# Transformer decoder layer: causal self-attention, quantised cross-attention, block-routed feed-forward

A Trainium2 kernel in raw Bass, and a series of changes to it. Each change is traced through the code, then its result is given.

`make_plan` builds one list of operations for four batches, and the tensor, scalar, vector and GpSimd engines each walk that list in order and run the part of each operation that falls to them, if any; the sync engine issues the loads. The tensor engine claims seven PSUM banks in rotation with `claim` and raises `filled` once for each bank use, and `where` gives the number of each use. The other engines wait with `wait_filled` for a bank and with `wait_for` on a per-buffer semaphore in `sig`, whose target is `b * PER[name] + i + 1`. On the vector engine `steps` hands out `do`, which adds 1 to a semaphore, and `done`, which waits for all the steps counted so far. Shared scratch such as `q_tmp`, `q_scale` and `q_int` serves the weight preparation in `prep` first and the cross-attention of each batch later.

## The inputs

The reference program's inputs, by name, type and shape:

~~~text
x: float32 [4, 256, 256]
ctx_2048: float32 [4, 256, 256]
mask_BxSxS2_ff0: float32 [4, 256, 256]
L0_attn_Wqkv: float32 [256, 2560]
L0_attn_Wo: float32 [2048, 256]
L0_xattn_wq: float32 [256, 256]
L0_xattn_bq: float32 [256]
L0_xattn_wk: float32 [256, 256]
L0_xattn_bk: float32 [256]
L0_xattn_wv: float32 [256, 256]
L0_xattn_bv: float32 [256]
L0_xattn_wo: float32 [256, 256]
L0_xattn_bo: float32 [256]
L0_ffn_Wr: float32 [16, 256]
L0_ffn_br: float32 [16]
L0_ffn_W1: float32 [1024, 256]
L0_ffn_W2: float32 [256, 1024]
~~~

## The kernel

This version passes the check below. Parts that the changes do not touch are left out, as marked.

~~~python
from contextlib import ExitStack
import ml_dtypes
import numpy as np
import concourse.bass as bass
from concourse import mybir
F32 = mybir.dt.float32
F32R = mybir.dt.float32r
BF16 = mybir.dt.bfloat16
ACT = mybir.ActivationFunctionType
ALU = mybir.AluOpType
AX_X = mybir.AxisListType.X
P = 128
B, T, C = 4, 256, 256
TT = T // P
CK = C // P
NH, NKV, HD = 16, 2, 128
PAIRS = NH // 2
QUADS = NH // 4
SCALE = 0.08838834764831845
SOFTCAP = 30.0
XH, XD = 16, C // 16
XPAIRS = XH // 2
XW = 2 * XD
NBLK, BLK, TOPK = 16, 64, 4
HID = NBLK * BLK
HT = HID // P
EPS_LN, EPS_Q, QMAX = 1e-5, 1e-8, 127.0
ROUND = 12582912.0
NBANK = 7
NEAR = 3
PIECES = 5
PW = (NH + 2 * NKV) * HD // PIECES
# ... lines 33 to 51 left out
def rest_ops(b):
    ops = [("ctx", b, 0), ("ctx", b, 1), ("quant_x", b, 0), *(("turn_k", b, i) for i in range(QUADS)),
           ("turn_x", b, 0), ("query", b, 0), ("turn_q", b, 0)]
    for hp in range(XPAIRS + 1):
        if hp < XPAIRS:
            ops.append(("xscore", b, hp))
        if hp % 2 == 0 and hp + 2 < XPAIRS:
            ops.append(("turn_q", b, hp // 2 + 1))
        if hp >= 1:
# ... lines 61 to 67 left out
def merge(first, second):
    out, j = [], 0
    for i, op in enumerate(first):
        out.append(op)
        until = (i + 1) * len(second) // len(first)
        out += second[j:until]
        j = until
    return out
def make_plan():
    plan = []
    for op in attention_ops(0):
        kind, _, i = op
        if kind == "rot" and i == 0:
            plan += [("piece", 0, 0), ("piece", 0, 1)]
        if kind == "rot" and i % 2 and i < PAIRS - 1:
            plan.append(("piece", 0, (i + 3) // 2))
        if kind == "proj" and i == 0:
            plan += [("prep", 0, 0), ("prep", 0, 1)]
        plan.append(op)
    for b in range(B - 1):
        plan += merge(attention_ops(b + 1), rest_ops(b))
    return plan + rest_ops(B - 1)
BANKS = {"rot": 1, "val": 1, "near": 1, "far": 1, "mix": 1, "turn": 1, "ctx": 1, "turn_x": 1, "query": 1,
         "turn_k": 1, "turn_q": 1, "xscore": 2, "turn_p": 1, "xmix": 1, "turn_o": 1, "turn_ox": 1,
         "outproj": 1, "turn_z": 1, "route": 1, "turn_r": 1, "turn_m": 1, "hidden": HT, "ffn": 1,
         "prep": 2}
PER = {"x_hi": 1, "x_lo": 1, "roped": 3 * (PAIRS + 1), "rotated": PAIRS + 1, "values": 1,
       "capped": PAIRS + QUADS, "expd": PAIRS + QUADS, "causal": PAIRS + QUADS, "attn_rec": NH,
# ... lines 96 to 101 left out
def build_decoder(nc, x, xT, ctxT, mask, wqkv, wo, wkvT, xwq, xwo, xbias, wrT, br, w1T, w2T,
                  cos, sin, ident, identb, pick, before, out):
    plan = make_plan()
    where = {}
    n_uses = 0
    for kind, b, i in plan:
        for k in range(BANKS.get(kind, 0)):
            where[kind, b, i, k] = n_uses
            n_uses += 1
    used = sorted(where, key=where.get)
    with ExitStack() as ctx:
        def sb(name, shape, dt=F32, parts=P):
            return ctx.enter_context(nc.sbuf_tensor(name, [parts, *shape], dt))
        def sem(name):
            return ctx.enter_context(nc.semaphore(name))
        banks = [ctx.enter_context(nc.psum_tensor(f"bank{i}", [P, 512], F32)) for i in range(NBANK)]
        acc = ctx.enter_context(nc.psum_tensor("acc", [P, TT, C], F32))
# ... lines 119 to 182 left out
        sig = {name: sem(name) for name in PER}
        filled = sem("filled")
        x_in, xtok_in, ctx_in, mask_in = sem("x_in"), sem("xtok_in"), sem("ctx_in"), sem("mask_in")
        piece_in = [sem(f"piece_in{i}") for i in range(PIECES)]
        tables_in, wkv_in, xw_in, xbias_in = sem("tables_in"), sem("wkv_in"), sem("xw_in"), sem("xbias_in")
        wo_in, ffn_in, route_in = sem("wo_in"), sem("ffn_in"), sem("route_in")
        piece_hi, piece_lo = sem("piece_hi"), sem("piece_lo")
        ones_set, bias_scaled = sem("ones_set"), sem("bias_scaled")
        quant_w, scale_diag, xw_T_done, xw_scale_done = (sem("quant_w"), sem("scale_diag"),
                                                         sem("xw_T_done"), sem("xw_scale_done"))
        def count(name, b, i=0):
            return b * PER[name] + i + 1
        def wait_for(eng, name, b, i=0):
            if b >= 0:
                eng.wait_ge(sig[name], count(name, b, i))
        def bank(kind, b, i=0, k=0):
            return banks[where[kind, b, i, k] % NBANK]
        def wait_filled(eng, kind, b, i=0, k=0):
            if b >= 0:
                eng.wait_ge(filled, where[kind, b, i, k] + 1)
        tiles = [(k, i) for k, b_, i in attention_ops(0) if k in ("near", "far")]
        tile_at = {t: n for n, t in enumerate(tiles)}
        def released(key):
# ... lines 206 to 216 left out
            }
            if kind == "prep":
                return (xw_T_done if k == 0 else xw_scale_done), i + 1
            name, n = table[kind]
# ... lines 221 to 223 left out
        def _(sp):
            rows = lambda a: a.rearrange("(k p) n -> p k n", p=P)
            order = [PIECES - 1, *range(PIECES - 1)]
            def load_x(b):
                if b >= 1:
                    wait_for(sp, "x_lo", b - 1)
                sp.dma_start(xT_s[:], rows(xT[b])).then_inc(x_in, 16)
            def load_tokens(b):
                wait_for(sp, "ln1", b - 1, 7)
                sp.dma_start(x_s[:], rows(x[b])).then_inc(xtok_in, 16)
            def load_context(b):
                wait_filled(sp, "ctx", b - 1, 1)
                sp.dma_start(ctx_s[:], rows(ctxT[b])).then_inc(ctx_in, 16)
            def load_mask(b):
                wait_for(sp, "xmasked", b - 1, 5 * XPAIRS - 2)
                sp.dma_start(mask_s[:], rows(mask[b])).then_inc(mask_in, 16)
# ... lines 240 to 251 left out
            for w, a in enumerate((xwq, xwo)):
                sp.dma_start((z, y1)[w][:], rows(a)).then_inc(xw_in, 16)
            sp.dma_start(bias_s[:].rearrange("p a c -> p (a c)"), xbias.partition_broadcast(P)).then_inc(xbias_in, 16)
            sp.dma_start(wkv_s[:], rows(wkvT)).then_inc(wkv_in, 16)
            load_context(0)
# ... lines 257 to 259 left out
            sp.dma_start(w2_s[:], rows(w2T)).then_inc(ffn_in, 16)
            sp.dma_start(wr_s[:], rows(wrT)).then_inc(route_in, 16)
            sp.dma_start(br_s[:], br).then_inc(route_in, 16)
            sp.dma_start(pick_s[:], pick).then_inc(route_in, 16)
            sp.dma_start(before_s[:].rearrange("p i j -> p (i j)"), before).then_inc(route_in, 16)
            for b in range(B):
                if b + 1 < B:
# ... lines 267 to 275 left out
        def _(pe):
            mm, transpose = nc.tensor.matmul, nc.tensor.transpose
            def claim(kind, b, i=0, k=0):
                n = where[kind, b, i, k]
                if n >= NBANK:
                    pe.wait_ge(*released(used[n - NBANK]))
                return banks[n % NBANK]
            def three_pass(ps, lhs, rhs, k, last):
                for n, (i, j) in enumerate(((0, 0), (0, 1), (1, 0))):
                    ins = mm(ps, lhs[i], rhs[j], start=(k == 0 and n == 0), stop=(last and n == 2))
                return ins
            def rot(b, i):
                ps = claim("rot", b, i)
                wait_for(pe, "x_lo", b)
                pe.wait_ge(piece_lo, 1 if i == 0 else 2 + (i - 1) // 2)
                for m in range(2):
                    c0 = (NH + m if i == 0 else 2 * i - 2 + m) * HD
                    for k in range(CK):
                        w = [a[:, k, c0:c0 + HD] for a in (wq_hi, wq_lo)]
                        ins = three_pass(ps[:, m * T:(m + 1) * T], w, [x_hi[:, k, :], x_lo[:, k, :]], k, k == CK - 1)
                ins.then_inc(filled, 1)
            def val(b):
                ps = claim("val", b)
                wait_for(pe, "x_lo", b)
                c0 = (NH + NKV) * HD
                for t in range(TT):
                    for k in range(CK):
                        xk = [a[:, k, t * P:(t + 1) * P] for a in (x_hi, x_lo)]
                        w = [a[:, k, c0:c0 + NKV * HD] for a in (wq_hi, wq_lo)]
                        ins = three_pass(ps[:, t * C:(t + 1) * C], xk, w, k, k == CK - 1)
                ins.then_inc(filled, 1)
            def near(b, j):
                ps = claim("near", b, j)
                wait_for(pe, "rotated", b, j + 1)
                mm(ps[:, :], k_T[:, j // 4, 0:P], q_T[:, j % 4].rearrange("p h q -> p (h q)"),
                   start=True, stop=True).then_inc(filled, 1)
            def far(b, i):
                ps = claim("far", b, i)
                wait_for(pe, "rotated", b, 2 * i + 2)
                s = (2 * i) % 4
                mm(ps[:].rearrange("p (h q) -> p h q", h=4), k_T[:, i // 2, P:T],
                   q_T[:, s:s + 2, :, P:T].rearrange("p a h q -> p (a h) q"),
                   start=True, stop=True).then_inc(filled, 1)
            def mix(b, i):
                j, t = divmod(i, 2)
                ps = claim("mix", b, i)
                wait_for(pe, "values", b)
                wait_for(pe, "causal", b, tile_at["near", j])
                if t:
                    wait_for(pe, "causal", b, tile_at["far", j // 2])
                if b == 0 and i == 0:
                    pe.wait_ge(ones_set, 5)
                for m in range(2):
                    o = ps[:, m * (HD + 1):(m + 1) * (HD + 1)]
                    ins = mm(o, p_near[:, j % NEAR, m, t * P:(t + 1) * P], v_s[:, 0, j // 4, :],
                             start=True, stop=(t == 0))
                    if t:
                        ins = mm(o, p_far[:, (j // 2) % 2, 2 * (j % 2) + m, :], v_s[:, 1, j // 4, :],
                                 start=False, stop=True)
                ins.then_inc(filled, 1)
            def turn(b, j):
                ps = claim("turn", b, j)
                wait_for(pe, "attn", b, 2 * j + 1)
                for m in range(2):
                    for t in range(TT):
                        ins = transpose(ps[:, m * T + t * P:m * T + (t + 1) * P], a_s[:, j % 2, t, m, :], ident_s[:])
                ins.then_inc(filled, 1)
            def proj(b, j):
                wait_for(pe, "attn_T", b, j)
                if j == 0:
                    wait_for(pe, "ln1", b - 1, 0)
                    if b == 0:
                        pe.wait_ge(wo_in, 16)
                for t in range(TT):
                    for m in range(2):
                        ins = mm(acc[:, t, :], a_T[:, j % 2, m, t * P:(t + 1) * P], wo_s[:, 2 * j + m, :],
                                 start=(j == 0 and t == 0 and m == 0), stop=(j == PAIRS - 1 and m == 1),
                                 skip_group_check=True)
                ins.then_inc(sig["projected"], 1)
            def prep(i):
                ps = claim("prep", 0, i, 0)[:].bitcast(BF16)
                pe.wait_ge(quant_w, 7 * (i + 1))
                for k in range(CK):
                    for o in range(CK):
                        ins = transpose(ps[:, k * C + o * P:k * C + (o + 1) * P], q_int[:, o, k * P:(k + 1) * P],
                                        identb_s[:])
                ins.then_inc(filled, 1)
                ps = claim("prep", 0, i, 1)
                pe.wait_ge(scale_diag, CK * (i + 1))
                if i == 0:
                    pe.wait_ge(ones_set, 5)
                for o in range(CK):
                    ins = mm(ps[:, o * P:(o + 1) * P], ones[:], q_tmp[:, o, 0:P], start=True, stop=True)
                ins.then_inc(filled, 1)
            def context(b, t):
                ps = claim("ctx", b, t)
                pe.wait_ge(ctx_in, 16 * (b + 1))
                pe.wait_ge(wkv_in, 16)
                for k in range(CK):
                    ins = mm(ps[:, :], ctx_s[:, k, t * P:(t + 1) * P], wkv_s[:, k, :], start=(k == 0), stop=(k == CK - 1))
                ins.then_inc(filled, 1)
            def turn_ints(kind, b, signal):
                ps = claim(kind, b)[:].bitcast(BF16)
                wait_for(pe, signal, b, 6)
                for k in range(CK):
                    for t in range(TT):
                        ins = transpose(ps[:, k * T + t * P:k * T + (t + 1) * P], q_int[:, t, k * P:(k + 1) * P],
                                        identb_s[:])
                ins.then_inc(filled, 1)
            def int_product(kind, b, signal, w):
                ps = claim(kind, b)
                wait_for(pe, signal, b)
                if b == 0:
                    pe.wait_ge(xw_T_done, w + 1)
                for t in range(TT):
                    for k in range(CK):
                        ins = mm(ps[:, t * C:(t + 1) * C], q_intT[:, k, t * P:(t + 1) * P], xw_T[:, w, k, :],
                                 start=(k == 0), stop=(k == CK - 1))
                ins.then_inc(filled, 1)
            def stack(kind, b, i):
                ps = claim(kind, b, i)
                if kind == "turn_k":
                    wait_for(pe, "kv", b, 7)
                else:
                    wait_for(pe, "query", b, 4)
                for m in range(2):
                    for t in range(TT):
                        a = parts[:, t, 4 * i + 2 * m:4 * i + 2 * m + 2].rearrange("p h l c -> p (h l c)")
                        ins = transpose(ps[:, m * T + t * P:m * T + (t + 1) * P], a.bitcast(F32), ident_s[:])
                ins.then_inc(filled, 1)
            def xscore(b, hp):
                ps = [claim("xscore", b, hp, m) for m in range(2)]
                wait_for(pe, "k_T", b, hp // 2)
                wait_for(pe, "q_T", b, hp // 2)
                s, m2 = (hp // 2) % 2, hp % 2
                for t in range(TT):
                    for m in range(2):
                        r = slice(64 * m, 64 * m + 64)
                        ins = mm(ps[m][:, t * T:(t + 1) * T], qS[r, s, m2, t * P:(t + 1) * P], kS[r, hp // 2, m2, :],
                                 start=True, stop=True)
                        if t == TT - 1:
                            ins.then_inc(filled, 1)
            def turn_p(b, h):
                ps = claim("turn_p", b, h)
                hp, m = divmod(h, 2)
                wait_for(pe, "xexp", b, 4 * hp + 2 * m + 1)
                for k in range(TT):
                    for t in range(TT):
                        ins = transpose(ps[:, k * T + t * P:k * T + (t + 1) * P],
                                        xs[:, hp % 2, 2 * m + t, k * P:(k + 1) * P], ident_s[:])
                ins.then_inc(filled, 1)
            def xmix(b, g):
                ps = claim("xmix", b, g)
                wait_for(pe, "probs_T_even", b, 2 * g + 1)
                wait_for(pe, "probs_T_odd", b, 2 * g + 1)
                wait_for(pe, "kv", b, 5)
                for k in range(TT):
                    for m in range(4):
                        ins = mm(ps[XW * m:XW * (m + 1), 0:T], xv_s[:, k, 4 * g + m, :], xp_T[:, m // 2, m % 2, k, :],
                                 start=(k == 0), stop=(k == TT - 1))
                ins.then_inc(filled, 1)
            def turn_o(b, t):
                ps = claim("turn_o", b, t)
                wait_for(pe, "xout", b, QUADS - 1)
                for g in range(QUADS):
                    ins = transpose(ps[:, g * P:(g + 1) * P], xo_T[:, g, t * P:(t + 1) * P], ident_s[:])
                ins.then_inc(filled, 1)
            def turn_z(b):
                ps = claim("turn_z", b)
                wait_for(pe, "ln2", b, 10)
                for k in range(CK):
                    for t in range(TT):
                        ins = transpose(ps[:, k * T + t * P:k * T + (t + 1) * P], z[:, t, k * P:(k + 1) * P], ident_s[:])
                ins.then_inc(filled, 1)
            def route(b):
                ps = claim("route", b)
                wait_for(pe, "z_T", b)
                if b == 0:
                    pe.wait_ge(route_in, 64)
                for k in range(CK):
                    ins = mm(ps[0:NBLK, 0:T], wr_s[:, k, :], z_T[:, k, :], start=(k == 0), stop=(k == CK - 1))
                ins.then_inc(filled, 1)
            def turn_r(b):
                ps = claim("turn_r", b)
                wait_for(pe, "logits", b)
                for t in range(TT):
                    ins = transpose(ps[:, t * NBLK:(t + 1) * NBLK], lg_T[:, t * P:(t + 1) * P],
                                    ident_s[0:NBLK, 0:NBLK])
                ins.then_inc(filled, 1)
            def turn_m(b):
                ps = claim("turn_m", b)[:].bitcast(BF16)
                wait_for(pe, "route", b, 10)
                for t in range(TT):
                    ins = transpose(ps[0:NBLK, t * P:(t + 1) * P], keep[:, t, :], identb_s[:])
                ins.then_inc(filled, 1)
            def hidden(b):
                if b == 0:
                    pe.wait_ge(ffn_in, 32)
                for i in range(HT // 2):
                    ps = claim("hidden", b, 0, 2 * i)
                    for m in range(2):
                        for k in range(CK):
                            ins = mm(ps[:, m * T:(m + 1) * T], w1_s[:, k, (2 * i + m) * P:(2 * i + m + 1) * P],
                                     z_T[:, k, :], start=(k == 0), stop=(k == CK - 1))
                    ins.then_inc(filled, 1)
                    ps = claim("hidden", b, 0, 2 * i + 1)
                    wait_for(pe, "mask_T", b)
                    for m in range(2):
                        ins = mm(ps[:, m * T:(m + 1) * T], pick_s[:, 2 * i + m, :], keep_T[:], start=True, stop=True)
                    ins.then_inc(filled, 1)
            def ffn(b):
                ps = claim("ffn", b)
                wait_for(pe, "masked", b, HT // 2 - 1)
                for t in range(TT):
                    for n in range(HT):
                        ins = mm(ps[:, t * C:(t + 1) * C], g_T[:, n, t * P:(t + 1) * P], w2_s[:, n, :],
                                 start=(n == 0), stop=(n == HT - 1))
                ins.then_inc(filled, 1)
            pe.wait_ge(tables_in, 64)
            for kind, b, i in plan:
                if kind == "rot":
                    rot(b, i)
                elif kind == "val":
                    val(b)
# ... lines 500 to 507 left out
                elif kind == "proj":
                    proj(b, i)
                elif kind == "prep":
                    prep(i)
                elif kind == "ctx":
                    context(b, i)
# ... lines 514 to 544 left out
        def _(act):
            activation, copy = nc.scalar.activation, nc.scalar.copy
            def evacuate(dst, src, kind, b, i, k, name):
                wait_filled(act, kind, b, i, k)
                copy(dst, src).then_inc(sig[name], 1)
            def split_piece(n):
                act.wait_ge(piece_in[n], 16)
                c = PIECES - 1 if n == 0 else n - 1
                copy(wq_hi[:, :, c * PW:(c + 1) * PW], stage[:, n % 3]).then_inc(piece_hi, 1)
            def split_x(b):
                act.wait_ge(x_in, 16 * (b + 1))
                wait_filled(act, "rot", b - 1, PAIRS)
                copy(x_hi[:], xT_s[:]).then_inc(sig["x_hi"], 1)
            def val(b):
                wait_filled(act, "val", b)
                wait_filled(act, "mix", b - 1, NH - 1)
                copy(v_s[:, :, :, 0:HD], bank("val", b)[:].rearrange("p (t g d) -> p t g d", t=TT, g=NKV))\
                    .then_inc(sig["values"], 1)
# ... lines 563 to 575 left out
            def turn(b, j):
                if j < 2:
                    wait_for(act, "projected", b - 1, PAIRS - 2 + j)
                else:
                    wait_for(act, "projected", b, j - 2)
                evacuate(a_T[:, j % 2].rearrange("p h q -> p (h q)"), bank("turn", b, j)[:], "turn", b, j, 0, "attn_T")
            def prep(i):
                act.wait_ge(filled, where["prep", 0, i, 0] + 1)
                copy(xw_T[:, i].rearrange("p k c -> p (k c)"), bank("prep", 0, i, 0)[:].bitcast(BF16)[:, 0:CK * C])\
                    .then_inc(xw_T_done, 1)
            def stack(kind, b, i, dst, slots, name):
                if i >= slots:
                    wait_filled(act, "xscore", b, 2 * (i - slots) + 1, 1)
                else:
                    wait_filled(act, "xscore", b - 1, 2 * (i - slots + QUADS) + 1, 1)
                evacuate(dst[:, i % slots].rearrange("p a q -> p (a q)"), bank(kind, b, i)[:], kind, b, i, 0, name)
            def xexp(b, hp):
                for n in range(4):
                    wait_for(act, "xmasked", b, 5 * hp + 4)
                    activation(xs[:, hp % 2, n, :], xs[:, hp % 2, n, :], ACT.Exp, bias=xneg[:, hp % 2, n:n + 1])\
                        .then_inc(sig["xexp"], 1)
            def turn_p(b, h):
                if h % 2 == 0:
                    g = h // 4
                    wait_filled(act, "xmix", b if g else b - 1, g - 1 if g else QUADS - 1)
                    evacuate(xp_T[:, (h // 2) % 2, 0].rearrange("p k q -> p (k q)"), bank("turn_p", b, h)[:],
                             "turn_p", b, h, 0, "probs_T_even")
            def route_exp(b):
                wait_for(act, "route", b, 1)
                activation(prob[:], r_in[:], ACT.Exp).then_inc(sig["route_exp"], 1)
            def hidden(b):
                wait_filled(act, "ffn", b - 1)
                for i in range(HT // 2):
                    wait_filled(act, "hidden", b, 0, 2 * i)
                    activation(g_T[:, 2 * i:2 * i + 2, :].rearrange("p t n -> p (t n)"),
                               bank("hidden", b, 0, 2 * i)[:], ACT.Gelu).then_inc(sig["gelu"], 1)
            for kind, b, i in plan:
# ... lines 613 to 620 left out
                elif kind == "turn":
                    turn(b, i)
                elif kind == "prep":
                    prep(i)
                elif kind == "turn_k":
                    stack(kind, b, i, kS, QUADS, "k_T")
# ... lines 627 to 655 left out
        def _(dve):
            v = nc.vector
            def steps(semaphore, base):
                n = [base]
                def do(ins):
                    ins.then_inc(semaphore, 1)
                    n[0] += 1
                def done():
                    dve.wait_ge(semaphore, n[0])
                return do, done
            def split_piece(n):
                dve.wait_ge(piece_hi, n + 1)
                c = PIECES - 1 if n == 0 else n - 1
                cols = slice(c * PW, (c + 1) * PW)
                v.tensor_tensor(wq_lo[:, :, cols], stage[:, n % 3], wq_hi[:, :, cols].bitcast(F32), ALU.subtract)\
                    .then_inc(piece_lo, 1)
            def split_x(b):
                wait_for(dve, "x_hi", b)
                v.tensor_tensor(x_lo[:], xT_s[:], x_hi[:].bitcast(F32), ALU.subtract).then_inc(sig["x_lo"], 1)
# ... lines 675 to 701 left out
                rec = a_rec[:, i % 2, :].unsqueeze(2)
                v.reciprocal(rec, ps[:, :, HD:HD + 1]).then_inc(sig["attn_rec"], 1)
                wait_for(dve, "attn_rec", b, i)
                v.tensor_tensor(a_s[:, j % 2, t], ps[:, :, 0:HD], rec.to_broadcast([P, 2, HD]), ALU.mult)\
                    .then_inc(sig["attn"], 1)
            def layer_norm(n, b, do, done, h, y):
                done()
                for t in range(TT):
                    do(v.bn_stats(stats[n][:, t, :], h[:, t, :]))
                done()
                for t in range(TT):
                    do(v.bn_aggr(moments[n][:, t, :], stats[n][:, t, :]))
                done()
                do(v.tensor_scalar(var_eps[n][:], moments[n][:, :, 1], EPS_LN, None, ALU.add))
                dve.wait_ge(sig[f"rstd{n + 1}"], b + 1)
                for t in range(TT):
                    do(v.tensor_scalar(y[:, t, :], h[:, t, :], moments[n][:, t, 0:1], rstd[n][:, t:t + 1],
                                       ALU.subtract, ALU.mult))
            def norm1(b):
                wait_for(dve, "projected", b, PAIRS - 1)
                dve.wait_ge(xtok_in, 16 * (b + 1))
                do, done = steps(sig["ln1"], b * PER["ln1"])
                do(v.tensor_tensor(x_s[:], acc[:], x_s[:], ALU.add))
                wait_for(dve, "ln2", b - 1, 3)
                layer_norm(0, b, do, done, x_s, y1)
            def quantise(src, do, done):
                do(v.tensor_reduce(q_amax[:], src[:], AX_X, ALU.max, apply_absolute_value=True))
                done()
                do(v.tensor_scalar(q_scale[:], q_amax[:], 1.0 / QMAX, EPS_Q, ALU.mult, ALU.max))
                done()
                do(v.reciprocal(q_rs[:], q_scale[:]))
                done()
                for t in range(TT):
                    do(v.tensor_scalar(q_tmp[:, t, :], src[:, t, :], q_rs[:, t:t + 1], QMAX, ALU.mult, ALU.min))
                done()
                do(v.tensor_scalar(q_tmp[:], q_tmp[:], -QMAX, ROUND, ALU.max, ALU.add))
                done()
                do(v.tensor_scalar(q_int[:], q_tmp[:], ROUND, None, ALU.subtract))
            def prep(i):
                src = (z, y1)[i]
                dve.wait_ge(xw_in, 32)
                do, done = steps(quant_w, 7 * i)
                if i:
                    dve.wait_ge(filled, where["prep", 0, 0, 1] + 1)
                quantise(src, do, done)
                done()
                for o in range(CK):
                    v.tensor_scalar(q_tmp[:, o, 0:P], ident_s[:], q_scale[:, o:o + 1], None, ALU.mult)\
                        .then_inc(scale_diag, 1)
                factor = XD ** -0.5 if i == 0 else 1.0
                dve.wait_ge(filled, where["prep", 0, i, 1] + 1)
                v.tensor_scalar(xw_scale[:, i, :], bank("prep", 0, i, 1)[:, 0:C], factor, None, ALU.mult)\
                    .then_inc(xw_scale_done, 1)
                if i == 0:
                    dve.wait_ge(xbias_in, 16)
                    v.tensor_scalar(bias_s[:, 0, :], bias_s[:, 0, :], factor, None, ALU.mult).then_inc(bias_scaled, 1)
            def context(b, t):
                do, done = steps(sig["kv"], b * PER["kv"] + 4 * t)
                wait_filled(dve, "ctx", b, t)
                if t == 0:
                    wait_filled(dve, "xmix", b - 1, QUADS - 1)
                    wait_filled(dve, "turn_q", b - 1, QUADS - 1)
                    if b == 0:
                        dve.wait_ge(xbias_in, 16)
                        dve.wait_ge(filled, where["prep", 0, 1, 1] + 1)
                ps = bank("ctx", b, t)
                do(v.tensor_tensor(q_tmp[:, t, :], ps[:, 0:C], bias_s[:, 1, :], ALU.add))
                do(v.tensor_tensor(xv_s[:, t, :, 0:XD], ps[:, C:2 * C].rearrange("p (h c) -> p h c", h=XH),
                                   bias_s[:, 2, :].rearrange("p (h c) -> p h c", h=XH), ALU.add))
                done()
                k = q_tmp[:, t, :].rearrange("p (h c) -> p h c", h=XH).unsqueeze(2).to_broadcast([P, XH, 2, XD])
                do(v.tensor_copy(parts[:, t, :, 0:4:2, :], k))
                done()
                do(v.tensor_tensor(parts[:, t, :, 1:4:2, :], k, parts[:, t, :, 0:4:2, :].bitcast(F32), ALU.subtract))
            def quant_x(b):
                wait_filled(dve, "turn_ox", b - 1)
                if b == 0:
                    dve.wait_ge(filled, where["prep", 0, 1, 0] + 1)
                do, done = steps(sig["quant_y"], b * PER["quant_y"])
                wait_for(dve, "ln1", b, 7)
                quantise(y1, do, done)
            def dequantise(ps, w, do):
                for t in range(TT):
                    do(v.scalar_tensor_tensor(q_tmp[:, t, :], ps[:, t * C:(t + 1) * C], q_scale[:, t:t + 1],
                                              xw_scale[:, w, :], ALU.mult, ALU.mult))
            def query(b):
                wait_filled(dve, "query", b)
                if b == 0:
                    dve.wait_ge(xw_scale_done, 2)
                    dve.wait_ge(bias_scaled, 1)
                do, done = steps(sig["query"], b * PER["query"])
                dequantise(bank("query", b), 0, do)
                done()
                do(v.tensor_tensor(q_tmp[:], q_tmp[:], bias_s[:, 0:1, :].to_broadcast([P, TT, C]), ALU.add))
                done()
                wait_filled(dve, "turn_k", b, QUADS - 1)
                q = q_tmp[:].rearrange("p t (h c) -> p (t h) c", h=XH).unsqueeze(2).to_broadcast([P, TT * XH, 2, XD])
                qp = parts[:].rearrange("p t h l c -> p (t h) l c")
                do(v.tensor_copy(qp[:, :, 0:2, :], q))
                done()
                do(v.tensor_tensor(qp[:, :, 2:4, :], q, qp[:, :, 0:2, :].bitcast(F32), ALU.subtract))
            def xscore(b, hp):
                do, done = steps(sig["xmasked"], b * PER["xmasked"] + 5 * hp)
                if hp >= 2:
                    wait_filled(dve, "turn_p", b, 2 * hp - 3)
                else:
                    wait_filled(dve, "turn_p", b - 1, 2 * (hp + XPAIRS) - 3)
                if hp == 0:
                    dve.wait_ge(mask_in, 16 * (b + 1))
                s = hp % 2
                for m in range(2):
                    wait_filled(dve, "xscore", b, hp, m)
                    for t in range(TT):
                        n = 2 * m + t
                        do(v.tensor_tensor_reduce(out=xs[:, s, n, :], in0=bank("xscore", b, hp, m)[:, t * T:(t + 1) * T],
                                                  in1=mask_s[:, t, :], scale=1.0, scalar=-3.0e38, op0=ALU.add,
                                                  op1=ALU.max, accum_out=xmax[:, s, n:n + 1]))
                done()
                do(v.tensor_scalar(xneg[:, s, :], xmax[:, s, :], -1.0, None, ALU.mult))
            def turn_p(b, h):
                if h % 2:
                    g = h // 4
                    wait_filled(dve, "xmix", b if g else b - 1, g - 1 if g else QUADS - 1)
                    wait_filled(dve, "turn_p", b, h)
                    v.tensor_copy(xp_T[:, (h // 2) % 2, 1].rearrange("p k q -> p (k q)"), bank("turn_p", b, h)[:])\
                        .then_inc(sig["probs_T_odd"], 1)
            def turn_o(b, t):
                wait_filled(dve, "turn_o", b, t)
                ps = bank("turn_o", b, t)[:].rearrange("p (h w) -> p h w", w=XW)
                rec = xrec[:, t, :].unsqueeze(2)
                v.reciprocal(rec, ps[:, :, XD:XD + 1]).then_inc(sig["xattn"], 1)
                wait_for(dve, "xattn", b, 2 * t)
                v.tensor_tensor(q_tmp[:, t, :].rearrange("p (h c) -> p h c", h=XH), ps[:, :, 0:XD],
                                rec.to_broadcast([P, XH, XD]), ALU.mult).then_inc(sig["xattn"], 1)
            def quant_o(b):
                do, done = steps(sig["quant_o"], b * PER["quant_o"])
                wait_for(dve, "xattn", b, 2 * TT - 1)
                wait_for(dve, "query", b, 4)
                quantise(q_tmp, do, done)
            def outproj(b):
                wait_filled(dve, "outproj", b)
                do, done = steps(sig["ln2"], b * PER["ln2"])
                dequantise(bank("outproj", b), 1, do)
                done()
                do(v.tensor_tensor(q_tmp[:], q_tmp[:], bias_s[:, 3:4, :].to_broadcast([P, TT, C]), ALU.add))
                done()
                do(v.tensor_tensor(q_tmp[:], q_tmp[:], y1[:], ALU.add))
                wait_filled(dve, "turn_z", b - 1)
                wait_for(dve, "ln3", b - 1, 0)
                layer_norm(1, b, do, done, q_tmp, z)
            def router(b):
                do, done = steps(sig["route"], b * PER["route"])
                wait_filled(dve, "turn_r", b)
                ps = bank("turn_r", b)[:, 0:TT * NBLK].rearrange("p (t n) -> p t n", t=TT)
                wide = lambda a: a[:].unsqueeze(2).to_broadcast([P, TT, NBLK])
                do(v.tensor_reduce(r_max[:], ps, AX_X, ALU.max))
                done()
                do(v.tensor_tensor(r_in[:], ps, wide(r_max), ALU.subtract))
                wait_for(dve, "route_exp", b)
                do(v.tensor_reduce(r_sum[:], prob[:], AX_X, ALU.add))
                done()
                do(v.reciprocal(r_rec[:], r_sum[:]))
                done()
                do(v.tensor_tensor(prob[:], prob[:], wide(r_rec), ALU.mult))
                done()
                other = prob[:].unsqueeze(2).to_broadcast([P, TT, NBLK, NBLK])
                own = prob[:].unsqueeze(3).to_broadcast([P, TT, NBLK, NBLK])
                do(v.tensor_tensor(above[:], other, own, ALU.is_gt))
                do(v.tensor_tensor(equal[:], other, own, ALU.is_equal))
                done()
                if b == 0:
                    dve.wait_ge(route_in, 64)
                do(v.tensor_tensor(equal[:], equal[:], before_s[:].unsqueeze(1).to_broadcast([P, TT, NBLK, NBLK]),
                                   ALU.mult))
# ... lines 876 to 882 left out
            def hidden(b):
                for i in range(HT // 2):
                    g = g_T[:, 2 * i:2 * i + 2, :].rearrange("p t n -> p (t n)")
                    wait_for(dve, "gelu", b, i)
                    wait_filled(dve, "hidden", b, 0, 2 * i + 1)
                    v.tensor_tensor(g, g, bank("hidden", b, 0, 2 * i + 1)[:], ALU.mult).then_inc(sig["masked"], 1)
            def ffn(b):
                wait_filled(dve, "ffn", b)
                do, done = steps(sig["ln3"], b * PER["ln3"])
                do(v.tensor_tensor(h3.rearrange("p t c -> p (t c)"), bank("ffn", b)[:],
                                   z[:].rearrange("p t c -> p (t c)"), ALU.add))
                if b:
                    dve.wait_ge(sig["stored"], 16 * b)
                layer_norm(2, b, do, done, h3, y3)
            dve.wait_ge(tables_in, 64)
            for kind, b, i in plan:
# ... lines 899 to 906 left out
                elif kind == "norm1":
                    norm1(b)
                elif kind == "prep":
                    prep(i)
                elif kind == "ctx":
                    context(b, i)
# ... lines 913 to 933 left out
        def _(pool):
            g = nc.gpsimd
            def constants():
                g.memset(ones[:], 1.0).then_inc(ones_set, 1)
                g.memset(half[:], -0.5).then_inc(ones_set, 1)
                g.memset(v_s[:, :, :, HD:HD + 1], 1.0).then_inc(ones_set, 1)
                g.memset(xv_s[:, :, :, XD:XD + 1], 1.0).then_inc(ones_set, 1)
                g.memset(xv_s[:, :, :, XD + 1:XW], 0.0).then_inc(ones_set, 1)
            def rotate(b, i):
                n = b * (PAIRS + 1) + i
                dst = k_T[:] if i == 0 else q_T[:, (i - 1) % 4]
                wait_for(pool, "roped", b, 3 * i + 2)
                g.tensor_tensor(dst, dst, rope_t[:, n % 2], ALU.add).then_inc(sig["rotated"], 1)
            def causal(kind, b, i):
                wait_for(pool, "expd", b, tile_at[kind, i])
                p, heads = (p_near[:, i % NEAR, :, 0:P], 2) if kind == "near" else (p_far[:, i % 2], 4)
                g.affine_select(out=p, in_=p, compare_op=ALU.is_ge, fill=0.0, base=0,
                                pattern=[[0, heads], [1, P]], channel_multiplier=-1).then_inc(sig["causal"], 1)
            def inverse_root(n, b, name, step):
                wait_for(pool, name, b, step)
                g.tensor_tensor(rstd[n][:], var_eps[n][:], half[:], ALU.pow).then_inc(sig[f"rstd{n + 1}"], 1)
            constants()
            pool.wait_ge(ones_set, 5)
            for kind, b, i in plan:
                if kind == "rot":
# ... lines 959 to 967 left out
def rope_tables():
    freq = (np.float32(1.0) / np.float32(10000.0) ** (np.arange(0, HD, 2, dtype=np.float32) / np.float32(HD)))
    angle = np.outer(freq.astype(np.float32), np.arange(T, dtype=np.float32)).astype(np.float32)
    cos, sin = np.cos(angle), np.sin(angle)
    return np.concatenate([cos, cos]), np.concatenate([sin, -sin])
def kernel(**inputs):
# ... lines 974 to 1005 left out
    args = [nc.dram_tensor(k, v.shape, mybir.dt.from_np(v.dtype), kind="ExternalInput").ap() for k, v in arrays.items()]
    out = nc.dram_tensor("out_y", (B, T, C), F32, kind="ExternalOutput").ap()
# ... lines 1008 to 1011 left out
~~~

## The check

Each version is built for the chip and then run in the instruction-level simulator with its race detector on. The run must end, and the outputs must be finite and agree with the reference within bounds. A version can fail by a data race (a PSUM bank conflict among them), a semaphore race, a deadlock, NaN or inf, wrong values, a read of memory that it has not written, or a refusal by the build. The simulator fills memory that was never written with NaN and refuses most reads of bytes that still belong to an earlier tile.

## Change 1, to the kernel above

~~~diff
--- before.py
+++ after.py
@@ -761,9 +761,7 @@
                 if t == 0:
                     wait_filled(dve, "xmix", b - 1, QUADS - 1)
                     wait_filled(dve, "turn_q", b - 1, QUADS - 1)
-                    if b == 0:
-                        dve.wait_ge(xbias_in, 16)
-                        dve.wait_ge(filled, where["prep", 0, 1, 1] + 1)
+                    dve.wait_ge(xbias_in, 16)
                 ps = bank("ctx", b, t)
                 do(v.tensor_tensor(q_tmp[:, t, :], ps[:, 0:C], bias_s[:, 1, :], ALU.add))
                 do(v.tensor_tensor(xv_s[:, t, :, 0:XD], ps[:, C:2 * C].rearrange("p (h c) -> p h c", h=XH),
~~~

The change drops the wait in `context` on `filled` for the second `prep` and makes the wait on `xbias_in` unconditional in `b`. Two things are to be checked: whether the `ones` matmuls of `prep` have finished reading `q_tmp` before `context` overwrites it, and whether `xbias_in` stands at 16 or more in every batch.

In `prep` the tensor engine reads `q_tmp[:, o, 0:P]` for `o` 0 and 1, and the second matmul carries `then_inc(filled, 1)`. The Trainium skill's page on TensorE states that matmuls complete in program order, so this increment covers both reads. The vector engine's own `prep` with `i` at 1 executes `dve.wait_ge(filled, where["prep", 0, i, 1] + 1)` before it writes `xw_scale`, which is the same threshold as the dropped line.

`make_plan` adds both `prep` operations inside its loop over `attention_ops(0)`, and the `ctx` operations come from `rest_ops(0)`, merged in after that loop. The vector engine walks `plan` in order, so it has passed that threshold before `context` first writes `q_tmp`.

The load of `bias_s` adds 16 to `xbias_in` ahead of the batch loop. `wait_ge` asks for at least 16 and takes nothing away, and the target does not grow with `b`. The vector engine's `prep` with `i` at 0 already awaits this value, so all four batches find it reached.

Verdict: it passes the check.

Result: the version passed the check.

## Change 2, to the kernel above

~~~diff
--- before.py
+++ after.py
@@ -362,8 +362,6 @@
                 ins.then_inc(filled, 1)
                 ps = claim("prep", 0, i, 1)
                 pe.wait_ge(scale_diag, CK * (i + 1))
-                if i == 0:
-                    pe.wait_ge(ones_set, 5)
                 for o in range(CK):
                     ins = mm(ps[:, o * P:(o + 1) * P], ones[:], q_tmp[:, o, 0:P], start=True, stop=True)
                 ins.then_inc(filled, 1)
~~~

The change removes the tensor engine's wait on `ones_set` in `prep`, ahead of the matmuls that read `ones`. Two things are to be checked: whether an earlier wait in the tensor engine's order already covers the memset of `ones`, and whether the remaining wait on `scale_diag` covers all the `q_tmp` columns that these matmuls read.

`mix` holds `pe.wait_ge(ones_set, 5)` for `b` 0 and `i` 0, and the five memsets in `constants`, the one of `ones` included, add 1 each. `make_plan` places the two `prep` operations directly ahead of `("proj", 0, 0)`. That `proj` waits for `attn_T`, which the scalar engine copies from the tensor engine's `turn`; `turn` with `j` 0 waits for `attn` at 2. Those two increments come from the vector step that divides the `HD + 1`-wide heads written by `mix` 0 and 1.

So `mix` 0 stands before `proj` 0 in the tensor engine's queue, and with nothing between the `prep` pair and that `proj`, it stands before `prep` too. The memset of `ones` has been awaited there.

The vector loop in `prep` adds 1 to `scale_diag` for each of the `CK` = 2 blocks `q_tmp[:, o, 0:P]`. The remaining wait asks for 2, then 4. The third increment follows the vector wait for the first pair of matmuls, so a count of 2 means both blocks that they read.

Verdict: it passes the check.

Result: the version passed the check.

## Change 3, on top of change 2

~~~diff
--- before.py
+++ after.py
@@ -449,7 +449,7 @@
                 ps = claim("route", b)
                 wait_for(pe, "z_T", b)
                 if b == 0:
-                    pe.wait_ge(route_in, 64)
+                    pe.wait_ge(route_in, 32)
                 for k in range(CK):
                     ins = mm(ps[0:NBLK, 0:T], wr_s[:, k, :], z_T[:, k, :], start=(k == 0), stop=(k == CK - 1))
                 ins.then_inc(filled, 1)
~~~

The change lowers the tensor engine's wait on `route_in` in `route` from 64 to 32, while four loads increment that semaphore. Two things are to be checked: whether `pick_s` is sure to have landed before `hidden` reads it, and whether a count of 32 on `route_in` means that all of `wr_s` has landed.

`hidden` reads `pick_s` in the matmul with `keep_T`, behind `wait_for(pe, "mask_T", b)`. `keep_T` is the transposed `keep` from `turn_m`, which waits for `route` at 11 in batch 0. In `router` the vector engine passes `dve.wait_ge(route_in, 64)` after its seventh `do`, so a count of 11 implies that all four loads have landed. `pick_s` stays covered.

`route` reads `wr_s[:, k, :]` after `pe.wait_ge(route_in, 32)`. The loads of `wr_s`, `br_s`, `pick_s` and `before_s` are issued one after another, with no wait between them, and each adds 16 to `route_in`, 64 in all. The Trainium skill's page on DMA says that completion is not in issue order and that each of the up to 16 engines that a DMA runs on finishes independently and adds its own 1 to the semaphore.

A count of 32 can therefore consist of shares of all four, while part of `wr_s` is still in flight. The wait on `z_T` concerns another buffer. The matmul may start on router weights that have not landed.

Verdict: it fails with a semaphore race.

Result: the version failed with a semaphore race.

~~~text
SemaphoreRace: PE (I-1181) waits for semaphore $156 route_in >= 32, which can be met by SP (I-76) (incremented it to 16), SP (I-77) (incremented it to 32) and also by SP (I-78) (incremented it to 48), SP (I-79) (incremented it to 64): on hardware the wait may pass after either.
~~~
